# A change to a kernel

A Trainium2 kernel in raw Bass. Each change is traced through the code before it is run; then its result is given, and at the end why.

## The inputs

From the reference program:

~~~python
kernel_name = 'mk_adj_ffn_d1_adj_256_57b0e8'
~~~

The reference program's inputs, by name, type and shape:

~~~text
x: float32 [128, 128, 256]
adj: float32 [128, 128, 128]
L0_gnn_W: float32 [256, 256]
L0_gnn_a: float32 [512, 1]
L0_ffn_Wr: float32 [256, 8]
L0_ffn_br: float32 [8]
L0_ffn_W1: float32 [8, 256, 256]
L0_ffn_b1: float32 [8, 256]
L0_ffn_g1: float32 [8, 256]
L0_ffn_be1: float32 [8, 256]
L0_ffn_m1: float32 [8, 256]
L0_ffn_v1: float32 [8, 256]
L0_ffn_W2: float32 [8, 256, 256]
L0_ffn_b2: float32 [8, 256]
L0_ffn_g2: float32 [8, 256]
L0_ffn_be2: float32 [8, 256]
L0_ffn_m2: float32 [8, 256]
L0_ffn_v2: float32 [8, 256]
L0_ffn_Wo: float32 [8, 256, 256]
L0_ffn_bo: float32 [8, 256]
~~~

## The kernel

This version passes the check below. Parts that the changes do not touch are left out, as marked.

~~~python
from contextlib import ExitStack
import concourse.bass as bass
from concourse import mybir
F32 = mybir.dt.float32
F32R = mybir.dt.float32r
ALU = mybir.AluOpType
ACT = mybir.ActivationFunctionType
AX_X = mybir.AxisListType.X
P = 128
LN_EPS = 1e-5
ADJ_EPS = 1e-6
BN_EPS = 1e-3
SLOPE = 0.2
def wait(eng, sem, value):
    if isinstance(value, int) and value <= 0:
        return
    eng.wait_ge(sem, value)
def adj_ffn(nc, x, adj, gnn_w, gnn_a, wr, br, w1, b1, g1, be1, m1, v1, w2, b2, g2, be2, m2, v2, wo, bo, out):
    B, N, D = x.shape
    E = wr.shape[1]
    C = D // P
    GB = 4
    T = GB * N
    G = B // GB
    HB = GB // 2
    EC = E * C
    H = T // 2
    Q = 7
# ... lines 29 to 32 left out
    x1_dram = nc.dram_tensor("x1_scratch", (G, P, GB * D), F32, kind="Internal").ap()
    with ExitStack() as ctx:
        def sb(name, shape, dt=F32, stack=ctx):
            return stack.enter_context(nc.sbuf_tensor(name, shape, dt))
        def sem(name, stack=ctx):
            return stack.enter_context(nc.semaphore(name))
# ... lines 39 to 66 left out
        ps_wide = ctx.enter_context(nc.psum_tensor("ps_wide", [P, 2 * C, T], F32))
# ... lines 68 to 82 left out
        X_GROUPS = ((0, 3), (3, 5), (5, 7))
        B11, T1, B21, T2, T4, T3, B22, B12 = range(Q + 1)
        def load_x1(sp, t):
            wait(sp, xT_ready, t)
            sp.dma_start(x1t[:, :, :].rearrange("p b d -> p (b d)"), x1_dram[t]).then_inc(x1_loaded, 16)
        def tile_normalise(dve, t):
            dve.wait_ge(x1_loaded, 16 * (t + 1))
            for b4 in range(GB):
                last = nc.vector.tensor_scalar(x1t[:, b4, :], x1t[:, b4, :], mean_all[:, t, b4:b4 + 1],
                                               rstd_all[:, t, b4:b4 + 1], ALU.subtract, ALU.mult)
            last.then_inc(xn_ready, 1)
        def tile_transpose(pe, t, ps_x):
            pe.wait_ge(xn_ready, t + 1)
            for c in range(C):
                for b4 in range(GB):
                    last = nc.tensor.transpose(ps_x[:, c, b4 * N:(b4 + 1) * N], x1t[:, b4, c * P:(c + 1) * P],
                                               ident[:, :])
            last.then_inc(xT_ready, 1)
        def tile_copy(act, t, ps_x):
            act.wait_ge(xT_ready, t + 1)
            wait(act, xqlo_done, 3 * t)
            for c, (first, step) in enumerate(((B11, B12 - B11), (B21, B22 - B21))):
                last = nc.scalar.activation(xs[:, first:first + step + 1:step, :],
                                            ps_x[:, c, :].rearrange("p (t n) -> p t n", n=H), ACT.Copy)
            last.then_inc(xs_copied, 1)
        def tile_sums(pool, t):
            pool.wait_ge(xs_copied, t + 1)
            nc.gpsimd.tensor_tensor(xs[:, T1, :], xs[:, B12, :], xs[:, B11, :], ALU.subtract).then_inc(xs_sum, 1)
            nc.gpsimd.tensor_tensor(xs[:, T3, :], xs[:, B22, :], xs[:, B12, :], ALU.subtract).then_inc(xs_sum, 1)
            pool.wait_ge(xs_sum, 4 * t + 2)
            nc.gpsimd.tensor_tensor(xs[:, T2, :], xs[:, B22, :], xs[:, T1, :], ALU.subtract).then_inc(xs_sum, 1)
            pool.wait_ge(xs_sum, 4 * t + 3)
            nc.gpsimd.tensor_tensor(xs[:, T4, :], xs[:, B21, :], xs[:, T2, :], ALU.subtract).then_inc(xs_sum, 1)
        def tile_high(act, t, group):
            act.wait_ge(xs_sum, 4 * (t + 1))
            q = slice(*X_GROUPS[group])
            nc.scalar.activation(xq_hi[:, q, :], xs[:, q, :], ACT.Copy).then_inc(xqhi_done, 1)
        def tile_low(dve, t, group):
            dve.wait_ge(xqhi_done, 3 * t + group + 1)
            q = slice(*X_GROUPS[group])
            nc.vector.tensor_tensor(xq_lo[:, q, :], xs[:, q, :], xq_hi[:, q, :].bitcast(F32),
                                    ALU.subtract).then_inc(xqlo_done, 1)
        def product(acc_ps, i, src_hi, src_lo, m, start, stop):
            cols = slice(m * P, (m + 1) * P)
            terms = [(w, s, c) for c in range(C) for w, s in ((w_hi, src_hi), (w_hi, src_lo), (w_lo, src_hi))]
            for n, (w, s, c) in enumerate(terms):
                mm = nc.tensor.matmul(acc_ps, w[:, i, c, cols], s[:, c, :], start=start and n == 0,
                                      stop=stop and n == len(terms) - 1)
            return mm
        def add_group(g):
            p = g % 2
            for b4 in range(GB):
                last = nc.vector.scalar_tensor_tensor(out=acc[:, b4, :], in0=x1[p][:, b4, :],
                                                      scalar=rstd_all[:, g, b4:b4 + 1], in1=acc[:, b4, :],
                                                      op0=ALU.mult, op1=ALU.add)
            last.then_inc(acc_done, 1)
        with ExitStack() as sa:
            def sba(name, shape, dt=F32):
                return sb(name, shape, dt, sa)
            def ps(name, shape):
                return sa.enter_context(nc.psum_tensor(name, shape, F32))
# ... lines 144 to 236 left out
            N_SMALL = 2 * 5 + 3
            K0, K1, K2 = 3, 3 + E, G // 2 - 1
            assert K2 - K1 == E // 2
            def num(g):
                return 2 * g[0] + g[1]
            def ago(g, n):
                q = g[1] - n
                return (g[0] + q // 2, q % 2)
            def exists(g):
                return not isinstance(g[0], int) or 0 <= num(g) < G
            def over_groups(eng, step):
                for i in range(-2, 2 * K0):
                    step((i // 2, i % 2), 0)
                for layer, (low, high) in ((1, (K0, K1)), (2, (K1, K2))):
                    with eng.Fori(low, high) as k:
                        step((k, 0), layer)
                        step((k, 1), layer)
                for i in range(2 * K2, G + 2):
                    step((i // 2, i % 2), 0)
            def is_step(g, n):
                return isinstance(g[0], int) and num(g) == n
            BN_STEP = 0
            ps_x0 = ps_l2
            def second(g):
                return 2 * (g[0] - K1) + g[1]
# ... lines 262 to 264 left out
                def load_x(g):
                    p = g[1]
                    wait(sp, xn_done, num(g) - 1)
                    sp.dma_start(x_sb[p][:, :, :], x_g[num(g)]).then_inc(x_loaded[p], 16)
# ... lines 269 to 319 left out
            def _(pool):
# ... lines 321 to 359 left out
                def step(g, layer):
# ... lines 361 to 371 left out
                    t = ago(g, 3)
                    if exists(t) and not is_step(t, G - 1):
                        p = t[1]
                        pool.wait_ge(stats2_done, num(t) + 1)
# ... lines 376 to 382 left out
                        pool.wait_ge(rstd2_done, num(t) + 1)
                    if exists(t) and not is_step(t, G - 2) and not is_step(t, G - 1):
                        wait(pool, acc_high_done, num(t))
                        nc.gpsimd.tensor_tensor(x1s_high[:, :, :], x1[p][:, HB:, :],
# ... lines 387 to 427 left out
                def normalise(g):
                    p = g[1]
                    act.wait_ge(nb1_done, num(g) + 1)
                    wait(act, xnT_ready, num(g))
                    for b4 in range(GB):
                        last = nc.scalar.activation(xn[:, b4, :], x_sb[p][:, b4, :], ACT.Identity,
                                                    bias=nb1[p][:, b4:b4 + 1], scale=rstd1[p][:, b4:b4 + 1])
                    last.then_inc(xn_done, 1)
# ... lines 436 to 491 left out
            def _(dve):
                def stats_1(g, b4):
                    if b4 == 0:
                        wait(dve, stats1_done, num(g))
                        dve.wait_ge(x_loaded[g[1]], 16 * (g[0] + 1))
                    part = nc.vector.bn_stats(st1[:, b4, :], x_sb[g[1]][:, b4, :])
                    if b4 == GB - 1:
                        part.then_inc(bnst1, 1)
                def stats_2(g, b4):
                    if b4 == 0:
                        wait(dve, stats2_done, num(g))
                        dve.wait_ge(x1_done, num(g) + 1)
                    part = nc.vector.bn_stats(st2[:, b4, :], x1[g[1]][:, b4, :])
                    if b4 == GB - 1:
                        part.then_inc(bnst2, 1)
                def aggregate_1(g):
                    for b4 in range(GB):
                        last = nc.vector.bn_aggr(mv1[g[1]][:, b4, :], st1[:, b4, :])
                    last.then_inc(stats1_done, 1)
                def aggregate_2(g):
                    for b4 in range(GB):
                        last = nc.vector.bn_aggr(mv2[g[1]][:, b4, :], st2[:, b4, :])
                    last.then_inc(stats2_done, 1)
                def step(g, layer):
# ... lines 516 to 519 left out
                    def stats_part(b4):
                        if exists(nxt):
                            stats_1(nxt, b4)
# ... lines 523 to 566 left out
                    if exists(b):
# ... lines 568 to 581 left out
                        last.then_inc(x1_done, 1)
                    with_stats = exists(b) and not is_step(b, G - 1)
                    if exists(a):
                        dve.wait_ge(e_done, num(a) + 1)
# ... lines 586 to 633 left out
                def project(g, graphs):
                    for b4 in graphs:
                        for c in range(C):
                            mm = nc.tensor.matmul(ps_wide[:, b4, 0:D + 2], xnT[:, c, b4 * N:(b4 + 1) * N],
                                                  gw[:, c, :], start=(c == 0), stop=(c == C - 1))
                    return mm
# ... lines 640 to 675 left out
                                last.then_inc(h_low_ready, 1)
                        last.then_inc(h_ready, 1)
                    if exists(g):
                        project(g, range(GB // 2, GB)).then_inc(wh_ready, 1)
                    if exists(nxt):
                        pe.wait_ge(xn_done, num(nxt) + 1)
                        wait(pe, xnT_copied, num(nxt))
                        for c in range(C):
                            wait(pe, (x1_low_done, x1_done)[c], num(b) + 1)
                            for b4 in range(GB):
                                last = nc.tensor.transpose(ps_xT[:, c, b4 * N:(b4 + 1) * N],
                                                           xn[:, b4, c * P:(c + 1) * P], ident[:, :])
                        last.then_inc(xnT_ready, 1)
                    if is_step(g, BN_STEP - 1):
                        pe.wait_ge(small_loaded, 16 * N_SMALL)
                        for r in range(10):
                            last = nc.tensor.transpose(ps_bn[:, r, :], bn_rows[:, r // 5, r % 5, :],
                                                       ident[0:EC, 0:EC])
                        last.then_inc(bn_T, 1)
                over_groups(pe, step)
        with ExitStack() as sbk:
            def sbb(name, shape, dt=F32):
                return sb(name, shape, dt, sbk)
            def psb(name, shape):
                return sbk.enter_context(nc.psum_tensor(name, shape, F32))
            last_ve = sbb("last_ve", [P, GB])
            mean_rstd = sbb("mean_rstd", [P, G, GB])
            feat_sum = sbb("feat_sum", [P, D])
            mean_sum = sbb("mean_sum", [P, 1])
            feat = sbb("feat", [P, D])
            featT = sbb("featT", [P, C, P])
            logits = sbb("logits", [P, E])
            neg_max = sbb("neg_max", [P, 1])
            e_w = sbb("e_w", [P, E])
            e_sum = sbb("e_sum", [P, 1])
            e_rinv = sbb("e_rinv", [P, 1])
            w_node = sbb("w_node", [P, E])
            w_nodeT = sbb("w_nodeT", [E, P])
            bias_out = sbb("bias_out", [P, D])
            v = sbb("v", [P, 3, H])
            z = sbb("z", [P, C, T])
            h1_hi = sbb("h1_hi", [P, C, T], F32R)
            h1_lo = sbb("h1_lo", [P, C, T], F32R)
            h2w = h2
            h2_hi = [sbb(f"h2_hi{i}", [P, C, T], F32R) for i in range(2)]
            h2_lo = [sbb(f"h2_lo{i}", [P, C, T], F32R) for i in range(2)]
            wo_hi = sbb("wo_hi", [P, E, C, D], F32R)
            wo_lo = sbb("wo_lo", [P, E, C, D], F32R)
            ps_y = psb("ps_y", [P, GB, D])
            ps_t = psb("ps_t", [P, C * T])
            ps_t_x = ps_t[:, :].rearrange("p (c n) -> p c n", c=C)
            def semb(name):
                return sem(name, sbk)
            w3_loaded = [semb(f"w3_loaded{i}") for i in range(2)]
            w3_hi_done = semb("w3_hi_done")
            w3_done = semb("w3_done")
            last_ve_done = semb("last_ve_done")
            last_rstd_done = semb("last_rstd_done")
            mean_rstd_done = semb("mean_rstd_done")
            feat_sum_done = semb("feat_sum_done")
            feat_done = semb("feat_done")
            featT_ready = semb("featT_ready")
            featT_copied = semb("featT_copied")
            logits_ready = semb("logits_ready")
            logits_done = semb("logits_done")
            neg_max_done = semb("neg_max_done")
            e_w_done = semb("e_w_done")
            e_sum_done = semb("e_sum_done")
            e_rinv_done = semb("e_rinv_done")
            w_node_done = semb("w_node_done")
            w_rows_ready = semb("w_rows_ready")
            w_bc_done = semb("w_bc_done")
            w_nodeT_ready = semb("w_nodeT_ready")
            w_nodeT_copied = semb("w_nodeT_copied")
            bias_ready = semb("bias_ready")
            bias_out_done = semb("bias_out_done")
            p1_done = semb("p1_done")
            p2_done = semb("p2_done")
            p4_done = semb("p4_done")
            p7_done = semb("p7_done")
            p3_done = semb("p3_done")
            v1_done = semb("v1_done")
            v2_done = semb("v2_done")
            v3_done = semb("v3_done")
            z2_done = semb("z2_done")
            z1_done = semb("z1_done")
            hi1_done = semb("hi1_done")
            lo1_done = semb("lo1_done")
            l2_done = semb("l2_done")
            r2_done = semb("r2_done")
            m2_done = semb("m2_done")
            hi2_done = semb("hi2_done")
            lo2_done = semb("lo2_done")
            l3_done = semb("l3_done")
            res_loaded_b = semb("res_loaded_b")
            resb_done = semb("resb_done")
            out_done = semb("out_done")
            out_stored = semb("out_stored")
            UNITS = E * G
            LEAD = 3
            def unit(t, n):
                return (t + n // E, n % E)
            def uno(u):
                return E * u[0] + u[1]
            def exists_unit(u):
                return not isinstance(u[0], int) or 0 <= uno(u) < UNITS
            def over_tiles(eng, step):
                for n in range(LEAD + 1):
                    step(0, n)
                for n in range(LEAD + 1, LEAD + 1 + E):
                    step(0, n)
                with eng.Fori(1, G - 1) as t:
                    for n in range(LEAD + 1, LEAD + 1 + E):
                        step(t, n)
                for n in range(LEAD + 1, LEAD + 1 + E):
                    step(G - 1, n)
            def starts(u, n):
                return isinstance(u[0], int) and uno(u) == n
            block = sbk.enter_context(nc.Block())
            @block.sync
            def _(sp):
                for p in range(2):
                    sp.wait_ge(x1_stored[p], 16 * (G // 2))
                def body(t, last):
                    if not last:
                        load_x1(sp, t + 1)
                    if isinstance(t, int) and t == 0:
                        for e in range(E):
                            wait(sp, w3_done, e - 1)
                            sp.dma_start(w_half[e % 2].rearrange("p (c n) -> p c n", c=C),
                                         wo[e].rearrange("(c p) n -> p c n", p=P)).then_inc(w3_loaded[e % 2], 16)
                        sp.wait_ge(feat_sum_done, 1)
                    wait(sp, out_stored, 16 * t)
                    sp.dma_start(resb[:, :, :].rearrange("p b d -> p (b d)"), x1_dram[t]).then_inc(res_loaded_b, 16)
                    sp.wait_ge(out_done, 2 * (t + 1))
                    sp.dma_start(out_g[t], resb[:, :, :]).then_inc(out_stored, 16)
                body(0, False)
                with sp.Fori(1, G - 1) as t:
                    body(t, False)
                body(G - 1, True)
                sp.wait_ge(out_stored, 16 * G)
            @block.gpsimd
            def _(pool):
                p = (G - 1) % 2
                pool.wait_ge(last_stats_done, 1)
                nc.gpsimd.tensor_tensor(last_ve[:, :], last_mv[:, :, 1], eps_cols[:, :], ALU.add).then_inc(last_ve_done, 1)
                nc.gpsimd.tensor_tensor(mean_all[:, G - 1, :], last_mv[:, :, 0], ones_cols[:, :], ALU.mult)
                pool.wait_ge(last_ve_done, 1)
                nc.gpsimd.tensor_tensor(rstd_all[:, G - 1, :], last_ve[:, :], minus_half[:, 0:GB],
                                        ALU.pow).then_inc(last_rstd_done, 1)
                pool.wait_ge(last_rstd_done, 1)
                nc.gpsimd.tensor_tensor(mean_rstd[:, :, :], mean_all[:, :, :], rstd_all[:, :, :],
                                        ALU.mult).then_inc(mean_rstd_done, 1)
                for e in range(E):
                    pool.wait_ge(w3_hi_done, e + 1)
                    nc.gpsimd.tensor_tensor(wo_lo[:, e, :, :].rearrange("p c n -> p (c n)"), w_half[e % 2],
                                            wo_hi[:, e, :, :].rearrange("p c n -> p (c n)").bitcast(F32),
                                            ALU.subtract).then_inc(w3_done, 1)
                pool.wait_ge(bias_out_done, 1)
                def body(t, last):
                    pool.wait_ge(res_loaded_b, 16 * (t + 1))
                    nc.gpsimd.tensor_tensor(resb[:, :, :], resb[:, :, :],
                                            bias_out[:, None, :].to_broadcast([P, GB, D]),
                                            ALU.add).then_inc(resb_done, 1)
                    if not last:
                        tile_sums(pool, t + 1)
                body(0, False)
                with pool.Fori(1, G - 1) as t:
                    body(t, False)
                body(G - 1, True)
            @block.scalar
            def _(act):
                def high_1(u):
                    act.wait_ge(z1_done, uno(u) + 1)
                    act.wait_ge(z2_done, uno(u) + 1)
                    wait(act, l2_done, C * uno(u))
                    nc.scalar.activation(h1_hi[:, :, :], z[:, :, :], ACT.Relu).then_inc(hi1_done, 1)
                def copy_sum(u, slot, m, done):
                    cols = slice(C * u[1] + m, C * u[1] + m + 1)
                    nc.scalar.activation(v[:, slot, :], ps_l1[:, 0, 0:H], ACT.Identity, bias=bn_cols[:, 1, cols],
                                         scale=bn_cols[:, 0, cols]).then_inc(done, 1)
                def relu_2(u, m):
                    act.wait_ge(l2_done, C * uno(u) + m + 1)
                    if m == 0:
                        wait(act, lo2_done, uno(u))
                    cols = slice(C * u[1] + m, C * u[1] + m + 1)
                    nc.scalar.activation(h2[:, m, :], ps_l2[:, m, :], ACT.Relu, bias=bn_cols[:, 3, cols],
                                         scale=bn_cols[:, 2, cols]).then_inc(r2_done, 1)
                def high_2(u):
                    act.wait_ge(m2_done, uno(u) + 1)
                    wait(act, l3_done, 2 * (uno(u) - 1))
                    nc.scalar.activation(h2_hi[u[1] % 2][:, :, :], h2w[:, :, :], ACT.Copy).then_inc(hi2_done, 1)
                def step(t, n):
                    new, prev, old = unit(t, n), unit(t, n - 1), unit(t, n - 2)
                    if exists_unit(prev):
                        high_1(prev)
                    if starts(new, 2):
                        act.wait_ge(featT_ready, 1)
                        nc.scalar.activation(featT[:, :, :], ps_t[:, 0:D].rearrange("p (c n) -> p c n", c=C),
                                             ACT.Copy, scale=1.0 / B).then_inc(featT_copied, 1)
                    if exists_unit(new):
                        act.wait_ge(p1_done, uno(new) + 1)
                        wait(act, z1_done, uno(new))
                        copy_sum(new, 0, 0, v1_done)
                    if exists_unit(old):
                        relu_2(old, 1)
                    if new[1] == E - 1 and exists_unit(unit(t, n + 1)):
                        act.wait_ge(p2_done, uno(new) + 1)
                        tile_high(act, unit(t, n + 1)[0], 0)
                    if exists_unit(new):
                        act.wait_ge(p4_done, uno(new) + 1)
                        copy_sum(new, 1, 0, v2_done)
                    if starts(new, 2):
                        act.wait_ge(neg_max_done, 1)
                        nc.scalar.activation(e_w[:, :], logits[:, :], ACT.Exp, bias=neg_max[:, :]).then_inc(e_w_done, 1)
                        act.wait_ge(w_rows_ready, 1)
                        nc.scalar.activation(w_bc[:, :, :], ps_y[:, :, :].rearrange("p b (e n) -> p (b e) n", n=P),
                                             ACT.Copy).then_inc(w_bc_done, 1)
                        act.wait_ge(w_nodeT_ready, 1)
                        nc.scalar.activation(w_nodeT[:, :], ps_t[0:E, 0:P], ACT.Copy).then_inc(w_nodeT_copied, 1)
                    if exists_unit(old):
                        high_2(old)
                    if new[1] == E - 1 and exists_unit(unit(t, n + 1)):
                        tile_high(act, unit(t, n + 1)[0], 1)
                    if exists_unit(new):
                        act.wait_ge(p7_done, uno(new) + 1)
                        wait(act, z2_done, uno(new))
                        copy_sum(new, 2, 1, v3_done)
                    if starts(new, 2):
                        act.wait_ge(bias_ready, 1)
                        nc.scalar.activation(bias_out[:, :], ps_t[:, T:T + D], ACT.Copy).then_inc(bias_out_done, 1)
                    if exists_unit(prev):
                        relu_2(prev, 0)
                    if new[1] == E - 2 and exists_unit(unit(t, n + 2)):
                        tile_copy(act, unit(t, n + 2)[0], ps_t_x)
                    if new[1] == E - 1 and exists_unit(unit(t, n + 1)):
                        act.wait_ge(p3_done, uno(new) + 1)
                        tile_high(act, unit(t, n + 1)[0], 2)
                    if isinstance(new[0], int) and uno(new) < E // 2:
                        for e in range(2 * uno(new), 2 * uno(new) + 2):
                            act.wait_ge(w3_loaded[e % 2], 16 * (e // 2 + 1))
                            nc.scalar.activation(wo_hi[:, e, :, :].rearrange("p c n -> p (c n)"), w_half[e % 2],
                                                 ACT.Copy).then_inc(w3_hi_done, 1)
                over_tiles(act, step)
            @block.vector
            def _(dve):
                def sum_2(u):
                    e = u[1]
                    dve.wait_ge(v3_done, uno(u) + 1)
                    wait(dve, lo1_done, uno(u))
                    nc.vector.scalar_tensor_tensor(out=z[:, 1, :].rearrange("p (t n) -> p t n", n=H),
                                                   in0=ps_l1[:, :, H:T], scalar=bn_cols[:, 0, C * e + 1:C * e + 2],
                                                   in1=v[:, 2:3, :].to_broadcast([P, 2, H]), op0=ALU.mult,
                                                   op1=ALU.add).then_inc(z2_done, 1)
                def sum_1(u):
                    e = u[1]
                    dve.wait_ge(p3_done, uno(u) + 1)
                    dve.wait_ge(v2_done, uno(u) + 1)
                    nc.vector.scalar_tensor_tensor(out=z[:, 0, :], in0=ps_l1[:, 1, :],
                                                   scalar=bn_cols[:, 0, C * e:C * e + 1],
                                                   in1=v[:, 0:2, :].rearrange("p t n -> p (t n)"), op0=ALU.mult,
                                                   op1=ALU.add).then_inc(z1_done, 1)
                def low_1(u):
                    dve.wait_ge(hi1_done, uno(u) + 1)
                    nc.vector.scalar_tensor_tensor(out=h1_lo[:, :, :], in0=z[:, :, :], scalar=0.0,
                                                   in1=h1_hi[:, :, :].bitcast(F32), op0=ALU.max,
                                                   op1=ALU.subtract).then_inc(lo1_done, 1)
                def gate_2(u):
                    e = u[1]
                    dve.wait_ge(r2_done, C * (uno(u) + 1))
                    nc.vector.tensor_tensor(h2w[:, :, :].rearrange("p c (b n) -> p (c b) n", n=N),
                                            h2[:, :, :].rearrange("p c (b n) -> p (c b) n", n=N),
                                            w_bc[:, e:e + 1, :].to_broadcast([P, C * GB, N]),
                                            ALU.mult).then_inc(m2_done, 1)
                def low_2(u):
                    p = u[1] % 2
                    dve.wait_ge(hi2_done, uno(u) + 1)
                    nc.vector.tensor_tensor(h2_lo[p][:, :, :], h2w[:, :, :], h2_hi[p][:, :, :].bitcast(F32),
                                            ALU.subtract).then_inc(lo2_done, 1)
                def out_add(t, half):
                    g = slice(half * HB, (half + 1) * HB)
                    dve.wait_ge(l3_done, 2 * E * t + 2 * E - 1 + half)
                    dve.wait_ge(resb_done, t + 1)
                    nc.vector.tensor_tensor(resb[:, g, :], ps_y[:, g, :], resb[:, g, :],
                                            ALU.add).then_inc(out_done, 1)
                def feature_mean():
                    dve.wait_ge(acc_done, 1)
                    dve.wait_ge(last_rstd_done, 1)
                    add_group(G - 1)
                    dve.wait_ge(mean_rstd_done, 1)
                    nc.vector.reduce_sum(mean_sum[:, :], mean_rstd[:, :, :].rearrange("p g b -> p (g b)"), AX_X)
                    dve.wait_ge(acc_done, 2)
                    nc.vector.tensor_reduce(feat_sum[:, :], acc[:, :, :].rearrange("p b d -> p d b"), AX_X,
                                            ALU.add).then_inc(feat_sum_done, 1)
                    dve.wait_ge(feat_sum_done, 1)
                    nc.vector.tensor_scalar(feat[:, :], feat_sum[:, :], mean_sum[:, :], None,
                                            ALU.subtract).then_inc(feat_done, 1)
                def gate_softmax():
                    dve.wait_ge(logits_ready, 1)
                    nc.vector.tensor_tensor(logits[:, :], ps_t[:, T:T + E], br_sb[:, :],
                                            ALU.add).then_inc(logits_done, 1)
                    dve.wait_ge(logits_done, 1)
                    nc.vector.tensor_reduce(neg_max[:, :], logits[:, :], AX_X, ALU.max,
                                            negate=True).then_inc(neg_max_done, 1)
                    dve.wait_ge(e_w_done, 1)
                    nc.vector.reduce_sum(e_sum[:, :], e_w[:, :], AX_X).then_inc(e_sum_done, 1)
                    dve.wait_ge(e_sum_done, 1)
                    nc.vector.reciprocal(e_rinv[:, :], e_sum[:, :]).then_inc(e_rinv_done, 1)
                    dve.wait_ge(e_rinv_done, 1)
                    nc.vector.tensor_scalar(w_node[:, :], e_w[:, :], e_rinv[:, :], None,
                                            ALU.mult).then_inc(w_node_done, 1)
                def step(t, n):
                    new, prev, old = unit(t, n), unit(t, n - 1), unit(t, n - 2)
                    done = unit(t, n - LEAD)
                    if exists_unit(prev):
                        low_1(prev)
                    if starts(new, 1):
                        feature_mean()
                    if starts(new, 2):
                        gate_softmax()
                        dve.wait_ge(w_bc_done, 1)
                    if exists_unit(old):
                        gate_2(old)
                    if new[1] == E - 1 and exists_unit(unit(t, n + 1)):
                        tile_low(dve, unit(t, n + 1)[0], 0)
                    if done[1] == E - 1 and exists_unit(done):
                        out_add(done[0], 0)
                        out_add(done[0], 1)
                    if exists_unit(new):
                        sum_2(new)
                    if exists_unit(old):
                        low_2(old)
                    if new[1] == E - 1 and exists_unit(unit(t, n + 1)):
                        tile_low(dve, unit(t, n + 1)[0], 1)
                    if exists_unit(new):
                        sum_1(new)
                    if new[1] == E - 1 and exists_unit(unit(t, n + 1)):
                        tile_low(dve, unit(t, n + 1)[0], 2)
                    if new[1] == E - 4 and exists_unit(unit(t, n + 4)):
                        tile_normalise(dve, unit(t, n + 4)[0])
                over_tiles(dve, step)
            @block.tensor
            def _(pe):
                def strassen(out_ps, e, q, start, stop):
                    terms = ((wq_hi, xq_hi), (wq_lo, xq_hi), (wq_hi, xq_lo))
                    for n, (w, x) in enumerate(terms):
                        mm = nc.tensor.matmul(out_ps, w[:, e, q, :], x[:, q, :], start=start and n == 0,
                                              stop=stop and n == len(terms) - 1, skip_group_check=True)
                    return mm
                a_sum, a_p4 = ps_l1[:, 0, 0:H], ps_l1[:, 0, H:T]
                x_p2, x_p5 = ps_l1[:, 1, 0:H], ps_l1[:, 1, H:T]
                def layer_2(u, m):
                    product(ps_l2[:, m, :], u[1], h1_hi, h1_lo, m, True, True).then_inc(l2_done, 1)
                def layer_3(u, half):
                    e = u[1]
                    hi, lo = h2_hi[e % 2], h2_lo[e % 2]
                    per_bank = T // D
                    for b4 in range(half * HB, (half + 1) * HB):
                        cols = slice(b4 * N, (b4 + 1) * N)
                        terms = [(h, w, c) for c in range(C) for h, w in ((hi, wo_hi), (hi, wo_lo), (lo, wo_hi))]
                        for k, (h, w, c) in enumerate(terms):
                            mm = nc.tensor.matmul(ps_y[:, b4, :], h[:, c, cols], w[:, e, c, :],
                                                  start=(e == 0 and k == 0 and b4 % per_bank == 0),
                                                  stop=(e == E - 1 and k == len(terms) - 1
                                                        and b4 % per_bank == per_bank - 1))
                    mm.then_inc(l3_done, 1)
                def step(t, n):
                    new, prev, done = unit(t, n), unit(t, n - 1), unit(t, n - LEAD)
                    e, tile = new[1], new[0]
                    if exists_unit(new):
                        if e == 0:
                            pe.wait_ge(xqlo_done, 3 * tile + 1)
                        wait(pe, z2_done, uno(new))
                        strassen(a_sum, e, 0, True, False).then_inc(p1_done, 1)
                        wait(pe, z1_done, uno(new))
                        strassen(x_p5, e, 1, True, False)
                        strassen(x_p2, e, 2, False, False).then_inc(p2_done, 1)
                    if starts(new, 2):
                        pe.wait_ge(feat_done, 1)
                        for c in range(C):
                            last = nc.tensor.transpose(ps_t[:, c * P:(c + 1) * P], feat[:, c * P:(c + 1) * P],
                                                       ident[:, :])
                        last.then_inc(featT_ready, 1)
                        pe.wait_ge(featT_copied, 1)
                        for c in range(C):
                            last = nc.tensor.matmul(ps_t[:, T:T + E], featT[:, c, :], wr_sb[:, c, :],
                                                    start=(c == 0), stop=(c == C - 1))
                        last.then_inc(logits_ready, 1)
                    if exists_unit(done):
                        pe.wait_ge(lo2_done, uno(done) + 1)
                        if starts(done, done[1]) and uno(done) < E:
                            pe.wait_ge(w3_done, uno(done) + 1)
                        if done[1] == 0:
                            wait(pe, out_done, 2 * done[0])
                        if starts(done, 0):
                            pe.wait_ge(w_bc_done, 1)
                        layer_3(done, 0)
                    if exists_unit(new):
                        pe.wait_ge(v1_done, uno(new) + 1)
                        if e == 0:
                            pe.wait_ge(xqlo_done, 3 * tile + 2)
                        strassen(a_sum, e, 3, False, False)
                        strassen(a_p4, e, 4, False, False).then_inc(p4_done, 1)
                    if starts(new, 2):
                        pe.wait_ge(w_node_done, 1)
                        w_rows = ps_y[:, :, :].rearrange("p b (e n) -> p (b e) n", n=P)
                        for k in range(E):
                            last = nc.tensor.matmul(w_rows[:, k, :], w_node[:, k:k + 1].to_broadcast([P, P]),
                                                    ident[:, :], start=True, stop=True)
                        last.then_inc(w_rows_ready, 1)
                        nc.tensor.transpose(ps_t[0:E, 0:P], w_node[:, :], ident[:, :]).then_inc(w_nodeT_ready, 1)
                        pe.wait_ge(w_nodeT_copied, 1)
                        nc.tensor.matmul(ps_t[:, T:T + D], w_nodeT[:, :], bo_sb[:, :], start=True,
                                         stop=True).then_inc(bias_ready, 1)
                    if exists_unit(done):
                        layer_3(done, 1)
                    if exists_unit(new):
                        pe.wait_ge(v2_done, uno(new) + 1)
                        if e == 0:
                            pe.wait_ge(xqlo_done, 3 * tile + 3)
                        strassen(a_sum, e, 5, False, True).then_inc(p7_done, 1)
                    if exists_unit(prev):
                        pe.wait_ge(lo1_done, uno(prev) + 1)
                        wait(pe, r2_done, C * uno(prev))
                        layer_2(prev, 0)
                    if exists_unit(new):
                        pe.wait_ge(z2_done, uno(new) + 1)
                        strassen(x_p5, e, 6, False, True).then_inc(p3_done, 1)
                    if exists_unit(prev):
                        layer_2(prev, 1)
                    if e == E - 3 and exists_unit(unit(t, n + 3)):
                        wait(pe, xs_copied, unit(t, n + 3)[0])
                        if isinstance(tile, int) and tile == 0:
                            pe.wait_ge(bias_out_done, 1)
                        tile_transpose(pe, unit(t, n + 3)[0], ps_t_x)
                over_tiles(pe, step)
_INS = ["x", "adj", "L0_gnn_W", "L0_gnn_a", "L0_ffn_Wr", "L0_ffn_br", "L0_ffn_W1", "L0_ffn_b1", "L0_ffn_g1",
        "L0_ffn_be1", "L0_ffn_m1", "L0_ffn_v1", "L0_ffn_W2", "L0_ffn_b2", "L0_ffn_g2", "L0_ffn_be2", "L0_ffn_m2",
        "L0_ffn_v2", "L0_ffn_Wo", "L0_ffn_bo"]
def kernel(**inputs):
    import numpy as _np
    import concourse.bacc as _bacc
    from concourse.bass_utils import run_bass_kernel_spmd as _run
    nc = _bacc.Bacc("TRN2", target_bir_lowering=False, num_devices=1)
    arrays, args = {}, []
    for name in _INS:
        a = _np.ascontiguousarray(inputs[name])
        arrays[f"in_{name}"] = a
        args.append(nc.dram_tensor(f"in_{name}", a.shape, mybir.dt.from_np(a.dtype), kind="ExternalInput").ap())
    out = nc.dram_tensor("out_0", inputs["x"].shape, F32, kind="ExternalOutput").ap()
    adj_ffn(nc, *args, out)
    r = _run(nc, [arrays], core_ids=[0])
    return r.results[0]["out_0"]
~~~

## The check

Each version is built for the chip and then run in the instruction-level simulator with its race detector on. The run must end, and the outputs must be finite and agree with the reference within bounds. A version can fail by a data race, a semaphore race, a deadlock, NaN or inf, wrong values, a read of memory that it has not written, or a refusal by the build. The simulator fills memory that was never written with NaN and refuses most reads of bytes that still belong to an earlier tile.

## Change 1, to the kernel above

~~~diff
--- before.py
+++ after.py
@@ -877,8 +877,8 @@
                         act.wait_ge(p1_done, uno(new) + 1)
                         wait(act, z1_done, uno(new))
                         copy_sum(new, 0, 0, v1_done)
-                    if exists_unit(old):
-                        relu_2(old, 1)
+                    if exists_unit(old) and not starts(old, 0):
+                        high_2(old)
                     if new[1] == E - 1 and exists_unit(unit(t, n + 1)):
                         act.wait_ge(p2_done, uno(new) + 1)
                         tile_high(act, unit(t, n + 1)[0], 0)
@@ -893,8 +893,9 @@
                                              ACT.Copy).then_inc(w_bc_done, 1)
                         act.wait_ge(w_nodeT_ready, 1)
                         nc.scalar.activation(w_nodeT[:, :], ps_t[0:E, 0:P], ACT.Copy).then_inc(w_nodeT_copied, 1)
-                    if exists_unit(old):
                         high_2(old)
+                    if exists_unit(prev):
+                        relu_2(prev, 0)
                     if new[1] == E - 1 and exists_unit(unit(t, n + 1)):
                         tile_high(act, unit(t, n + 1)[0], 1)
                     if exists_unit(new):
@@ -905,7 +906,7 @@
                         act.wait_ge(bias_ready, 1)
                         nc.scalar.activation(bias_out[:, :], ps_t[:, T:T + D], ACT.Copy).then_inc(bias_out_done, 1)
                     if exists_unit(prev):
-                        relu_2(prev, 0)
+                        relu_2(prev, 1)
                     if new[1] == E - 2 and exists_unit(unit(t, n + 2)):
                         tile_copy(act, unit(t, n + 2)[0], ps_t_x)
                     if new[1] == E - 1 and exists_unit(unit(t, n + 1)):
@@ -996,6 +997,7 @@
                         dve.wait_ge(w_bc_done, 1)
                     if exists_unit(old):
                         gate_2(old)
+                        low_2(old)
                     if new[1] == E - 1 and exists_unit(unit(t, n + 1)):
                         tile_low(dve, unit(t, n + 1)[0], 0)
                     if done[1] == E - 1 and exists_unit(done):
@@ -1003,8 +1005,6 @@
                         out_add(done[0], 1)
                     if exists_unit(new):
                         sum_2(new)
-                    if exists_unit(old):
-                        low_2(old)
                     if new[1] == E - 1 and exists_unit(unit(t, n + 1)):
                         tile_low(dve, unit(t, n + 1)[0], 1)
                     if exists_unit(new):
@@ -1061,15 +1061,10 @@
                             last = nc.tensor.matmul(ps_t[:, T:T + E], featT[:, c, :], wr_sb[:, c, :],
                                                     start=(c == 0), stop=(c == C - 1))
                         last.then_inc(logits_ready, 1)
-                    if exists_unit(done):
-                        pe.wait_ge(lo2_done, uno(done) + 1)
-                        if starts(done, done[1]) and uno(done) < E:
-                            pe.wait_ge(w3_done, uno(done) + 1)
-                        if done[1] == 0:
-                            wait(pe, out_done, 2 * done[0])
-                        if starts(done, 0):
-                            pe.wait_ge(w_bc_done, 1)
-                        layer_3(done, 0)
+                    if exists_unit(prev):
+                        pe.wait_ge(lo1_done, uno(prev) + 1)
+                        wait(pe, r2_done, C * uno(prev))
+                        layer_2(prev, 0)
                     if exists_unit(new):
                         pe.wait_ge(v1_done, uno(new) + 1)
                         if e == 0:
@@ -1087,22 +1082,27 @@
                         pe.wait_ge(w_nodeT_copied, 1)
                         nc.tensor.matmul(ps_t[:, T:T + D], w_nodeT[:, :], bo_sb[:, :], start=True,
                                          stop=True).then_inc(bias_ready, 1)
-                    if exists_unit(done):
-                        layer_3(done, 1)
+                    if exists_unit(prev):
+                        layer_2(prev, 1)
                     if exists_unit(new):
                         pe.wait_ge(v2_done, uno(new) + 1)
                         if e == 0:
                             pe.wait_ge(xqlo_done, 3 * tile + 3)
                         strassen(a_sum, e, 5, False, True).then_inc(p7_done, 1)
-                    if exists_unit(prev):
-                        pe.wait_ge(lo1_done, uno(prev) + 1)
-                        wait(pe, r2_done, C * uno(prev))
-                        layer_2(prev, 0)
+                    if exists_unit(done):
+                        pe.wait_ge(lo2_done, uno(done) + 1)
+                        if starts(done, done[1]) and uno(done) < E:
+                            pe.wait_ge(w3_done, uno(done) + 1)
+                        if done[1] == 0:
+                            wait(pe, out_done, 2 * done[0])
+                        if starts(done, 0):
+                            pe.wait_ge(w_bc_done, 1)
+                        layer_3(done, 0)
                     if exists_unit(new):
                         pe.wait_ge(z2_done, uno(new) + 1)
                         strassen(x_p5, e, 6, False, True).then_inc(p3_done, 1)
-                    if exists_unit(prev):
-                        layer_2(prev, 1)
+                    if exists_unit(done):
+                        layer_3(done, 1)
                     if e == E - 3 and exists_unit(unit(t, n + 3)):
                         wait(pe, xs_copied, unit(t, n + 3)[0])
                         if isinstance(tile, int) and tile == 0:
~~~

### Trace

1. Hunks in order.
   - ACT, two hunks: `relu_2(old, 1)` gives way to `high_2(old)` unless `starts(old, 0)`. The old `high_2(old)` site now lies inside `starts(new, 2)`, and `relu_2(prev, 0)` follows it. These touch h2, h2_hi, m2_done, r2_done and hi2_done.
   - ACT third: the late `relu_2(prev, 0)` becomes `relu_2(prev, 1)` (ps_l2 bank 1).
   - DVE: `low_2(old)` goes directly behind `gate_2(old)`.
   - PE: `layer_2(prev, 0)` and `layer_2(prev, 1)` move to the former layer_3 places. `layer_3(done, 0)` moves behind strassen q=5 and `layer_3(done, 1)` behind strassen q=6 (ps_y, l3_done).

2. Sizes. ps_y is [P, 4, D], and `w_rows` is copied whole into w_bc as E rows of 128. With N = 128 (`ident`-sized transposes) and D = 256 for C = 2, E = 8, T = 512 and H = 256. The assert `K2 - K1 == E // 2` gives G = 32.

3. Is h2 still protected? `relu_2(prev, 0)` waits lo2_done >= uno(prev), so low_2 of the unit before has read h2w. `relu_2(prev, 1)` follows it on ACT. `gate_2` waits for r2_done C*(u+1). `high_2` waits m2_done, and `low_2` waits hi2_done, which orders it behind gate_2's write even though they are now neighbours. Closed by those waits.

4. h2_hi and h2_lo slots. `wait(act, l3_done, 2 * (uno(u) - 1))` for u = n-2 asks for both halves of unit n-4, issued by PE in step n-1. h2_lo inherits this through hi2_done. Closed.

5. ps_l2 and h1. `layer_2(prev, 0)` waits lo1_done uno(prev)+1 and r2_done C*uno(prev); both relus of unit n-2 now run in step n-1. high_1 waits l2_done C*uno(u). Bank 0 is read by relu_2(.,0) while PE fills bank 1. No same-bank overlap.

6. First trips: does step 2 stall? `starts(old, 0)` suppresses the early high_2(0).
   - PE: q0..q2, featT transposes, logits, layer_2(1,0) needing lo1_done 2 (DVE `low_1(1)` precedes `gate_softmax`) and r2_done 2 (ACT step 1), then q3 and q4.
   - ACT: v1, p4, then e_w and w_bc, w_nodeT, and high_2(0), whose m2_done comes from gate_2(0) behind `dve.wait_ge(w_bc_done, 1)`.
   - ACT relu_2(1,0) needs lo2_done 1 from low_2(0), which is next on DVE.

   All are served.

7. Step 3: PE layer_3(0,0) follows q5 and waits lo2_done 1, w3_done 1 and w_bc_done 1, all available. layer_3(0,1) follows q6, which waits z2_done 4. DVE's `sum_2(3)` has no out_add before it here, because done[1] = 0. It passes.

8. Does the moved layer_3(.,1) meet out_add? DVE order in a step is low_1, gate_2, low_2, tile_low 0, `out_add(done[0], 0)`, `out_add(done[0], 1)`, then `sum_2(new)`. The first case with done[1] == 7 is n = 10: done = (0,7), prev = 9, new = (1,2) with uno 10.
   - PE: q5 (v2_done 11), layer_3(7,0), giving l3_done 15, then `pe.wait_ge(z2_done, uno(new) + 1)`, i.e. z2_done >= 11, then q6, then layer_3(7,1), giving l3_done 16.
   - DVE: out_add(0,0) waits l3_done 2*8*0+16-1 = 15, met. out_add(0,1) waits l3_done 16.

   z2_done 11 comes only from `sum_2(10)`, which is behind out_add(0,1) on DVE. l3_done 16 comes only from layer_3(7,1), which is behind the z2_done wait on PE. In the old order layer_3(done,1) preceded q5 and needed no z2_done 11.

9. Can anything break the cycle? VectorE's queue is strict FIFO per the Trainium skill (TensorE page). That page lets PE pull only LDWEIGHTS ahead, never a MATMUL, and a sequencer wait blocks what follows it. No other engine increments z2_done or l3_done. resb_done 1 is independent and arrives. ACT reaches copy_sum(10, 2), increments v3_done, then runs out of work behind DVE.

10. Remaining place: ps_y halves. b4 0,1 are bank 0 and b4 2,3 are bank 1. out_add of half 0 beside PE work touches another bank, and e == 0 waits `out_done`. No race is seen before step 10.

11. Weighing: data orders around h2, h2_hi, h1 and ps_l2 all close. The cycle at n = 10 depends on no timing: DVE waits l3_done 16 and PE waits z2_done 11, each held by the other. The forecast is a hang, repeated in principle at every tile end with a live new unit.

Verdict before the run: it deadlocks (chance of passing: 2 in 100).

### Result

The version deadlocked.

~~~text
DeadlockException: Deadlock detected!
simulate(): machine quiescent with 41 timeline(s) still parked — deadlock:
  core 0 I-2635: parked on SemWait { wait: SyncWait { sync_type: semaphore, id: 214, ant_name: Some("out_done"), wait_mode: sem_ge_imm, wait_value: Some(2), wait_reg: None }, receive_overhead_ns: 0 }
  core 0 I-2713: parked on SemWait { wait: SyncWait { sync_type: semaphore, id: 212, ant_name: Some("res_loaded_b"), wait_mode: sem_ge_reg, wait_value: None, wait_reg: Some("Pool_tmp_2710") }, receive_overhead_ns: 35 }
  core 0 I-2974: parked on SemWait { wait: SyncWait { sync_type: semaphore, id: 203, ant_name: Some("z1_done"), wait_mode: sem_ge_imm, wait_value: Some(11), wait_reg: None }, receive_overhead_ns: 4 }
  core 0 I-3513: parked on SemWait { wait: SyncWait { sync_type: semaphore, id: 211, ant_name: Some("l3_done"), wait_mode: sem_ge_imm, wait_value: Some(16), wait_reg: None }, receive_overhead_ns: 11 }
  core 0 I-4463: parked on SemWait { wait: SyncWait { sync_type: semaphore, id: 202, ant_name: Some("z2_done"), wait_mode: sem_ge_imm, wait_value: Some(11), wait_reg: None }, receive_overhead_ns: 29 }
[cut]
~~~

## Trying a fix

Step 8 found this. The vector engine's `l3_done` 16 is `out_add(0, 1)`; the tensor engine's `z2_done` 11 guards strassen q=6. The cut message's `out_done` 2, `z1_done` 11 and `res_loaded_b` follow. Half 1 must move behind `sum_2(new)`, keeping the new PE order.

~~~diff
--- before.py
+++ after.py
@@ -1003,7 +1003,8 @@
                     if done[1] == E - 1 and exists_unit(done):
                         out_add(done[0], 0)
-                        out_add(done[0], 1)
                     if exists_unit(new):
                         sum_2(new)
+                    if done[1] == E - 1 and exists_unit(done):
+                        out_add(done[0], 1)
                     if new[1] == E - 1 and exists_unit(unit(t, n + 1)):
                         tile_low(dve, unit(t, n + 1)[0], 1)
~~~

`out_add(0, 0)` needs only l3_done 15, which PE gives before its z2_done wait. Then `sum_2(10)` releases q=6 and `layer_3(done, 1)` with l3_done 16. `sum_1(10)` waits no longer than that, and `out_done` 2 arrives before tile 1 reuses ps_y in step 11. Counts and memory stay unchanged. The remaining risk is a later race or a left-out line that the early hang hid; the printed waits show none. Chance of passing: 93 in 100.

The patched version passed the check.

The pass confirms that the cycle at n = 10 is gone and that no second fault shows in the simulator; the patched version was not run on a chip. The patch cures the fault and keeps every move of the change. It gives up one overlap: in a step that runs `out_add`, `sum_1(new)` now stands behind `layer_3(done, 1)`, beyond its own `p3_done`. `out_add(0, 0)` needs `resb_done` 1 as well as `l3_done` 15; as step 9 says, that increment does not depend on the cycle.

## Why change 1 failed

Two in-order streams deadlock when each waits for an increment that stands behind the other's wait. The order within each stream comes from the code, and the Trainium skill's TensorE page makes VectorE strict FIFO and lets PE pull ahead only LDWEIGHTS. Before the change `layer_3(done, 1)` stood ahead of q=5 and needed no `z2_done` of the new unit, so both out_adds could precede `sum_2(new)`. A chip would hang too (not run).

The trace in hindsight. The forecast of the trace was right, and by the real cause; step 8 decided it. Step 9's claim that ACT finishes `copy_sum(10, 2)` agrees with where ACT is parked: only `relu_2(9, 1)`, whose `l2_done` 20 PE gives before q=5, stands between that call and `high_1(10)`, which waits for `z1_done` 11.

The run reaching n = 10 agrees with steps 6 and 7, that the first trips are served. The patched version keeps the moved relu_2, high_2, low_2, layer_2 and layer_3 calls, and its pass bears out steps 3 to 5 in the simulator only.

To carry over. When matmul groups are moved past a semaphore wait on PE, list each consumer of their completion on the other engines, and check that the increment PE now waits for is not held behind that consumer, directly or through a further engine's wait, especially in steps where a tile-end branch such as `out_add` first runs.
